# A change to a kernel

A Trainium2 kernel in raw Bass. Each change is traced through the code before it is run; then its result is given, and at the end why.

## The inputs

From the reference program:

~~~python
kernel_name = 'mk_cond_seq_d4_seqx_r4_98c09a'
~~~

The reference program's inputs, by name, type and shape:

~~~text
x: float32 [2, 1024, 256]
cond_1024: float32 [2, 256]
L0_cond_attention_weights: float32 [256, 16]
L0_cond_temperature: float32 [1, 1, 16]
L0_cond_values: float32 [256, 16, 64]
L0_cond_operator: float32 [1024, 256]
L0_cond_ff1: float32 [512, 256]
L0_cond_ff1_bias: float32 [1, 1, 256]
L0_cond_ff2: float32 [256, 256]
L0_cond_ff2_bias: float32 [1, 1, 256]
L0_cond_ln_gamma: float32 [256]
L0_cond_ln_beta: float32 [256]
L1_cond_norm1_w: float32 [256]
L1_cond_film1_w: float32 [256, 512]
L1_cond_film1_b: float32 [512]
L1_cond_q_w: float32 [256, 256]
L1_cond_q_b: float32 [256]
L1_cond_k_w: float32 [256, 256]
L1_cond_k_b: float32 [256]
L1_cond_v_w: float32 [256, 256]
L1_cond_v_b: float32 [256]
L1_cond_proj_w: float32 [256, 256]
L1_cond_proj_b: float32 [256]
L1_cond_norm2_w: float32 [256]
L1_cond_film2_w: float32 [256, 512]
L1_cond_film2_b: float32 [512]
L1_cond_mlp_w1: float32 [256, 1024]
L1_cond_mlp_b1: float32 [1024]
L1_cond_mlp_w2: float32 [1024, 256]
L1_cond_mlp_b2: float32 [256]
L2_cond_ln_g: float32 [256]
L2_cond_ln_b: float32 [256]
L2_cond_Wg: float32 [256, 256]
L2_cond_bg: float32 [256]
L2_cond_Wb: float32 [256, 256]
L2_cond_bb: float32 [256]
L2_cond_Wqkv: float32 [768, 256]
L2_cond_bqkv: float32 [768]
L2_cond_Wp: float32 [256, 256]
L2_cond_bp: float32 [256]
L2_cond_W1: float32 [1024, 256]
L2_cond_b1: float32 [1024]
L2_cond_W2: float32 [256, 1024]
L2_cond_b2: float32 [256]
L3_cond_W_ada: float32 [256, 256]
L3_cond_b_ada: float32 [256]
L3_cond_ln1_g: float32 [256]
L3_cond_ln1_b: float32 [256]
L3_cond_Wqkv: float32 [3072, 256]
L3_cond_qn_g: float32 [64]
L3_cond_qn_b: float32 [64]
L3_cond_kn_g: float32 [64]
L3_cond_kn_b: float32 [64]
L3_cond_Wout: float32 [256, 1024]
L3_cond_mlp_g: float32 [256]
L3_cond_mlp_b: float32 [256]
L3_cond_Wgate: float32 [8, 256]
L3_cond_fc1s: float32 [8, 1024, 256]
L3_cond_b1s: float32 [8, 1024]
L3_cond_fc2s: float32 [8, 256, 1024]
L3_cond_b2s: float32 [8, 256]
~~~

## The kernel

This version passes the check below. Parts that the changes do not touch are left out, as marked.

~~~python
from contextlib import ExitStack
import concourse.bass as bass
from concourse import mybir
F32 = mybir.dt.float32
BF16 = mybir.dt.bfloat16
F32R = mybir.dt.float32r
U32 = mybir.dt.uint32
I32 = mybir.dt.int32
ALU = mybir.AluOpType
ACT = mybir.ActivationFunctionType
AX = mybir.AxisListType
P = 128
# ... lines 13 to 22 left out
CAP = B * S // E
# ... lines 24 to 27 left out
    def sem(self, name):
        self.held.append(self.nc.alloc_semaphore(name=name))
        return self.held[-1]
# ... lines 31 to 36 left out
class Stage:
# ... lines 38 to 44 left out
    def sb(self, name, shape, dt=F32):
        return self.ctx.enter_context(self.nc.sbuf_tensor(f"{self.name}_{name}", shape, dt))
    def ps(self, name, shape=(P, C), dt=F32):
        return self.ctx.enter_context(self.nc.psum_tensor(f"{self.name}_{name}", list(shape), dt))
    def sem(self, name):
        return self.sems.sem(f"{self.name}_{name}")
# ... lines 51 to 190 left out
class CentredWeights:
# ... lines 192 to 212 left out
    def pool_centre(self, pool, k):
# ... lines 214 to 224 left out
        pool.tensor_tensor(qk, qk, self.mean[:, :].unsqueeze(2).broadcast_to([P, 2 * H, self.HD]),
                           ALU.subtract).then_inc(self.centred, 1)
        pool.wait_ge(self.centred, k + 1)
        for i in range(3):
# ... lines 229 to 232 left out
            pool.tensor_tensor(lo, self.raw[:, at], hi.bitcast(F32), ALU.subtract).then_inc(self.rest, 1)
def layer0(nc, sems, g, x, w, w1, w2, w3, nt):
    EPS_ATT, EPS_LN = 1e-30, 1e-6
    FT = H * 64 // P
    with Stage(nc, sems, "l0") as s:
# ... lines 238 to 246 left out
        b1 = s.sb("b1", [P, KF])
# ... lines 248 to 286 left out
        def _(sp):
# ... lines 288 to 297 left out
            sp.dma_start(b1[:, :], w["b1"].rearrange("a b (k p) -> p (a b k)", p=P), allow_slow_non_contiguous=True).then_inc(wload, 16)
# ... lines 299 to 311 left out
        def _(pool):
# ... lines 313 to 335 left out
            def lo_rows(c):
                cc = slice(c * C, (c + 1) * C)
                pool.wait_ge(attr, c + 1)
                pool.tensor_tensor(rhl[32:32 + H, c % 2, :], att[:, cc], rhl[0:H, c % 2, :].bitcast(F32), ALU.subtract).then_inc(los, 1)
# ... lines 340 to 347 left out
            for k in range(KF):
                pool.wait_ge(whi, k + 1)
                pool.tensor_tensor(val[1][:, k, :], val32[:, k, :], val[0][:, k, :].bitcast(F32), ALU.subtract).then_inc(vlo, 1)
            for c in range(NC):
# ... lines 352 to 362 left out
                for j in range(FT):
# ... lines 364 to 366 left out
                    pool.tensor_tensor(ap[1][:, n % 3, :], aT[:, n % 2, :], ap[0][:, n % 3, :].bitcast(F32),
                                       ALU.subtract).then_inc(alo, 1)
# ... lines 369 to 376 left out
        def _(act):
# ... lines 378 to 391 left out
            for b in range(B):
                act.wait_ge(attmax, b + 1)
                for c in range(S // C):
                    act.activation(att[:, b * S + c * C:b * S + (c + 1) * C], scores[b * 2 + c][0:H, :], ACT.Exp,
                                   bias=nbias[:, b:b + 1], scale=temp[:, 0:1]).then_inc(attexp, 1)
                if b == 0:
# ... lines 398 to 401 left out
                    for m in range(KF):
                        act.activation(hbias[:, m, :], bank[3][:, m * B:(m + 1) * B], ACT.Identity,
                                       bias=b1[:, m:m + 1]).then_inc(vecd, 1)
# ... lines 405 to 414 left out
            for c in range(NC):
# ... lines 416 to 433 left out
                for m in range(KF):
                    act.wait_ge(f1s, c * KF + m + 1)
                    act.activation(r1[:, m, :], bank[4 + m][:, :], ACT.Relu, bias=hbias[:, m, b:b + 1]).then_inc(f1c, 1)
# ... lines 437 to 565 left out
        def _(dve):
# ... lines 567 to 575 left out
            def csum_lo(c):
                dve.wait_ge(chi, (c + 1) * KF)
                for k in range(KF):
                    dve.tensor_tensor(cp[1][:, k, :], csum[:, k, c * C:(c + 1) * C], cp[0][:, k, :].bitcast(F32),
                                      ALU.subtract).then_inc(clo, 1)
# ... lines 581 to 621 left out
            dve.tensor_tensor(rhl[32:32 + H, 0, :], att[:, 0:C], rhl[0:H, 0, :].bitcast(F32), ALU.subtract).then_inc(los, 1)
            maxima(1)
            for h in range(2):
# ... lines 625 to 627 left out
                dve.tensor_tensor(op[1][:, at, :], merged[:, at, :], op[0][:, at, :].bitcast(F32), ALU.subtract).then_inc(olo, 1)
# ... lines 629 to 637 left out
            def layernorm(c):
                dve.wait_ge(rstds, c + 1)
                for tt in range(c * TC, (c + 1) * TC):
                    dve.tensor_scalar(X[:, tt, :], res[:, tt, :], mv[:, tt, 0:1], rstd[:, tt:tt + 1],
                                      ALU.subtract, ALU.mult).then_inc(lnd, 1)
# ... lines 643 to 691 left out
class NormTurn:
# ... lines 693 to 733 left out
    def dve_norm(self, dve, c):
# ... lines 735 to 737 left out
        for t in range(TC):
            tt = c * TC + t
            slot = self.slot(c, t)
            if self.mean:
                ins = dve.tensor_scalar(slot, self.X[:, tt, :], self.mv[:, tt, 0:1], self.rstd[:, tt:tt + 1],
                                        ALU.subtract, ALU.mult)
# ... lines 744 to 755 left out
    def act_scale(self, act, c):
        b = c * C // S
        for kf in range(KF):
            act.wait_ge(self.turned, c * KF + kf + 1)
            act.activation(self.out[:, c % self.bufs, kf, :], self.banks[kf][:, :], ACT.Identity,
                           bias=self.shift[:, kf, b:b + 1], scale=self.gain[:, kf, b:b + 1]).then_inc(self.ready, 1)
    def wait_ready(self, eng, c):
        eng.wait_ge(self.ready, (c + 1) * KF)
class CarriedNorm(NormTurn):
# ... lines 765 to 782 left out
    def act_scale_parts(self, act, c):
# ... lines 784 to 786 left out
        for kf in range(KF):
            act.wait_ge(self.turned, c * KF + kf + 1)
            for to, sem in ((self.out[:, c % self.bufs, kf, :], self.written), (self.parts[0][:, c % self.bufs, kf, :], self.ready)):
                act.activation(to, self.banks[kf][:, :], ACT.Identity, bias=self.shift[:, kf, b:b + 1],
                               scale=self.gain[:, kf, b:b + 1]).then_inc(sem, 1)
    def split_low(self, eng, c):
        for kf in range(KF):
            eng.wait_ge(self.ready, c * KF + kf + 1)
            eng.tensor_tensor(self.parts[1][:, c % self.bufs, kf, :], self.out[:, c % self.bufs, kf, :],
                              self.parts[0][:, c % self.bufs, kf, :].bitcast(F32), ALU.subtract).then_inc(self.split, 1)
# ... lines 797 to 803 left out
def layer1_qkv(nc, sems, g, w, norm):
    with Stage(nc, sems, "l1qkv") as s:
# ... lines 806 to 830 left out
        def _(act):
# ... lines 832 to 838 left out
            for k in range(KF):
                act.activation(bvr[:, k, :], g["ident"][:, :], ACT.Identity, bias=bvc[:, k:k + 1], scale=0.0).then_inc(bvx, 1)
            act.wait_ge(wvs, 1)
            act.activation(wv[:, :, :], bank[6][:, :], ACT.Copy).then_inc(wvd, 1)
            def qk(c):
                for n, (bias, sc) in enumerate(((bqs, SC), (bk, 1.0))):
                    for m in range(KF):
# ... lines 846 to 848 left out
                        act.activation(full[:, n * KF + m, :], bank[2 + n * KF + m][:, :], ACT.Identity,
                                       bias=bias[:, m:m + 1], scale=sc).then_inc(qkc, 1)
# ... lines 851 to 899 left out
        def _(dve):
# ... lines 901 to 912 left out
            for i in range(TC):
                dve.scalar_tensor_tensor(X[:, last + i, :], X[:, last + i, :], mv[:, i, 0:1], g["l0_gam"],
                                         ALU.subtract, ALU.mult).then_inc(gained0, 1)
# ... lines 916 to 944 left out
        def _(pool):
            for c in range(NC):
                for i in range(2 * KF):
                    pool.wait_ge(qkh, c * 4 + i + 1)
                    pool.tensor_tensor(qk_part(1, c, i), full[:, i, :], qk_part(0, c, i).bitcast(F32),
                                       ALU.subtract).then_inc(qkl, 1)
                for t in range(TC):
                    tt = c * TC + t
                    pool.wait_ge(vh, tt + 1)
                    pool.tensor_tensor(g["vp"][1][:, tt, :], vf[:, t, :], g["vp"][0][:, tt, :].bitcast(F32),
                                       ALU.subtract).then_inc(vl, 1)
def layer1_attention(nc, sems, g, w, nt):
    with Stage(nc, sems, "l1att") as s:
# ... lines 958 to 1020 left out
        def _(dve):
            def empty(t):
                for half in range(2):
                    dve.wait_ge(his, 2 * t + half + 1)
                    dve.tensor_tensor(place(1, t, half), ring[half][:, :].rearrange("p (k q) -> p k q", k=TC),
                                      place(0, t, half).bitcast(F32), ALU.subtract).then_inc(emptied, 1)
# ... lines 1027 to 1048 left out
        def _(act):
# ... lines 1050 to 1056 left out
            for t in range(T + 1):
                if t >= 1:
                    high(t - 1)
                if t < T:
# ... lines 1061 to 1063 left out
                    act.activation(prob[:, t % 2, :], score[t % 2][:, :], ACT.Exp, bias=nmax[:, t:t + 1],
# ... lines 1065 to 1067 left out
def layer1_mlp(nc, sems, g, w, w2nd, norm, nxt):
    F = 4 * D // P
    with Stage(nc, sems, "l1mlp") as s:
        X = g["X"]
        w1, w2 = s.sb("w1", [P, KF, 4 * D]), s.sb("w2", [P, F, D])
        b1, b2 = s.sb("b1", [P, F]), s.sb("b2", [P, D])
        xb = s.sb("xb", [P, T, D])
        y = s.sb("y", [P, 4, C])
        yp = [s.sb(f"y_{n}", [P, 2, F, C], F32R) for n in ("hi", "lo")]
        w1p = [s.sb(f"w1_{n}", [P, KF, 4 * D], F32R) for n in ("hi", "lo")]
        w2p = [s.sb(f"w2_{n}", [P, F, D], F32R) for n in ("hi", "lo")]
# ... lines 1079 to 1081 left out
        xbs, ups, upc, yhs, yls, downs, downc, whs, wls, xhs, xls = (s.sem(n) for n in (
            "bias_added", "up_sum", "gelu", "gelu_hi", "gelu_lo", "down_sum", "down_added", "weights_hi", "weights_lo",
# ... lines 1084 to 1092 left out
        def _(sp):
            sp.dma_start(w1[:, :, C:], w["w1"].rearrange("(k p) n -> p k n", p=P)[:, :, C:]).then_inc(wloaded[0], 16)
            sp.dma_start(w2[:, :, :], w["w2"].rearrange("(k p) n -> p k n", p=P)).then_inc(wloaded[1], 16)
            sp.dma_start(b1[:, :], columns(w["b1"]), allow_slow_non_contiguous=True).then_inc(loaded, 16)
# ... lines 1097 to 1104 left out
        def _(pool):
            pool.wait_ge(loaded, 32)
            for c in range(NC):
                if c >= 2:
                    pool.wait_ge(downs, (c - 1) * 2)
                for j in range(F):
                    n = c * F + j
                    pool.wait_ge(yhs, n + 1)
                    pool.tensor_tensor(yp[1][:, c % 2, j, :], y[:, n % 4, :], yp[0][:, c % 2, j, :].bitcast(F32),
                                       ALU.subtract).then_inc(yls, 1)
# ... lines 1115 to 1117 left out
        def _(act):
# ... lines 1119 to 1129 left out
            for c in range(NC):
# ... lines 1131 to 1133 left out
                for j in range(F):
                    n = c * F + j
# ... lines 1136 to 1138 left out
                    if n >= 4:
                        act.wait_ge(yls, n - 3)
                    act.activation(y[:, n % 4, :], bank[2 + n % 4][:, :], ACT.Gelu, bias=b1[:, j:j + 1]).then_inc(upc, 1)
# ... lines 1142 to 1144 left out
        def _(pe):
            nt.pe_turn(pe, 0)
            def down(c):
                pe.wait_ge(yls, (c + 1) * F)
# ... lines 1149 to 1151 left out
                for t in range(TC):
                    for j in range(F):
                        for i, (a, b) in enumerate(PASSES):
                            mm = pe.matmul(bank[6 + t // 2][:, (t % 2) * D:(t % 2 + 1) * D],
                                           yp[a][:, c % 2, j, t * P:(t + 1) * P], w2p[b][:, j, :],
                                           start=j == 0 and i == 0, stop=j == F - 1 and i == 2)
                    if t % 2:
                        mm.then_inc(downs, 1)
            for c in range(NC):
# ... lines 1161 to 1163 left out
                for j in range(F):
                    n = c * F + j
                    if n == 0 or n == F // 2:
# ... lines 1167 to 1179 left out
        def _(dve):
            def split(c):
                nt.wait_ready(dve, c)
                if c >= 2:
                    dve.wait_ge(ups, (c - 1) * F)
                for kf in range(KF):
                    dve.tensor_copy(xp[0][:, c % 2, kf, :], nt.out[:, c % 2, kf, :]).then_inc(xhs, 1)
                for kf in range(KF):
                    dve.wait_ge(xhs, c * KF + kf + 1)
                    dve.tensor_tensor(xp[1][:, c % 2, kf, :], nt.out[:, c % 2, kf, :], xp[0][:, c % 2, kf, :].bitcast(F32),
                                      ALU.subtract).then_inc(xls, 1)
            def residual(c):
                for t in range(c * TC, (c + 1) * TC):
                    dve.wait_ge(xbs, t + 1)
                    dve.wait_ge(downs, t // 2 + 1)
                    dve.tensor_tensor(X[:, t, :], bank[6 + t % TC // 2][:, (t % 2) * D:(t % 2 + 1) * D], xb[:, t, :],
                                      ALU.add).then_inc(downc, 1)
            def low(quads, made):
                for q in quads:
                    src, hi, lo = quarters[q]
                    dve.wait_ge(whs, q + 1)
                    dve.tensor_tensor(lo, src, hi.bitcast(F32), ALU.subtract).then_inc(made, 1)
# ... lines 1202 to 1206 left out
            for c in range(NC):
                for j in range(F):
                    n = c * F + j
# ... lines 1210 to 1213 left out
                    if c >= 2 and j == 0:
                        dve.wait_ge(downs, (c - 1) * 2)
                    dve.tensor_copy(yp[0][:, c % 2, j, :], y[:, n % 4, :]).then_inc(yhs, 1)
# ... lines 1217 to 1233 left out
class Heads:
# ... lines 1235 to 1278 left out
        for sem, value in self.pending:
# ... lines 1280 to 1377 left out
    def act_program(self, act):
# ... lines 1379 to 1382 left out
        def exponents(g):
# ... lines 1384 to 1387 left out
            act.activation(self.prob[:, q, :], self.score[g % 2][:, :], ACT.Exp, bias=self.nmax[:, q:q + 1],
# ... lines 1389 to 1414 left out
class NarrowPairs:
# ... lines 1416 to 1480 left out
        for sem, value in self.pending:
# ... lines 1482 to 1568 left out
    def dve_program(self, dve):
        for m in self.TURNS:
            for k in range(TB):
# ... lines 1572 to 1581 left out
                if tr == TB - 1:
# ... lines 1583 to 1588 left out
                    dve.tensor_tensor(parts[:, :, 1, :], nm, parts[:, :, 0, :].bitcast(F32), ALU.subtract).then_inc(self.split, 1)
# ... lines 1590 to 1610 left out
        for sem, value in self.pending:
# ... lines 1612 to 1644 left out
def layer2_qkv(nc, sems, g, w, norm):
    HD = D // H
    with Stage(nc, sems, "l2qkv") as s:
# ... lines 1648 to 1690 left out
        def _(pool):
            for k in range(KF):
                pool.wait_ge(whs, k + 1)
                pool.tensor_tensor(wparts[1][:, k], wv_[:, k], wparts[0][:, k].bitcast(F32), ALU.subtract).then_inc(wls, 1)
# ... lines 1695 to 1701 left out
        def _(act):
# ... lines 1703 to 1705 left out
            def qk(c):
                for n in range(4):
# ... lines 1708 to 1711 left out
                    act.activation(full[:, c % 2, n, :], bank[2 + n][:, :], ACT.Identity,
                                   bias=bc[:, m, i:i + 1]).then_inc(fulls, 1)
# ... lines 1714 to 1759 left out
        def _(dve):
# ... lines 1761 to 1763 left out
            def split(c):
# ... lines 1765 to 1767 left out
                for n in range(4):
# ... lines 1769 to 1771 left out
                    dve.tensor_tensor(lo[:, c % 2, n, :], full[:, c % 2, n, :], hi[:, c % 2, n, :].bitcast(F32),
                                      ALU.subtract).then_inc(los, 1)
# ... lines 1774 to 1802 left out
class HeadsToTokens:
# ... lines 1804 to 1815 left out
    def pool_split(self, pool, i):
# ... lines 1817 to 1819 left out
        pool.tensor_tensor(self.parts[1][:, at], self.wT[:, at], self.parts[0][:, at].bitcast(F32), ALU.subtract).then_inc(self.split, 1)
def project_out(nc, sems, g, name, o):
    J, W = o.J, 32
    with Stage(nc, sems, name) as s:
# ... lines 1824 to 1907 left out
        def _(dve):
            def low(c):
                for j in range(J):
# ... lines 1911 to 1913 left out
                    dve.tensor_tensor(parts[1][:, c % 2, j, :], o.raw[:, c % 2, j, :], parts[0][:, c % 2, j, :].bitcast(F32),
                                      ALU.subtract).then_inc(los, 1)
# ... lines 1916 to 2006 left out
class TokensL2:
# ... lines 2008 to 2050 left out
    def act_root(self, act, c):
        cs = slice(c * TC, (c + 1) * TC)
        act.wait_ge(self.inverse, c + 1 - self.nt.OWN)
        act.activation(self.rstd[:, cs], self.mv[:, cs, 1], ACT.Sqrt, bias=self.nt.eps_tile[:, 0:1]).then_inc(self.root, 1)
# ... lines 2055 to 2058 left out
    def dve_centre(self, dve, c, temp):
        for t in range(TC):
            tt = c * TC + t
            dve.scalar_tensor_tensor(temp(t), self.X[:, tt, :], self.mv[:, tt, 0:1],
                                     self.g["rgain2"][:, tt // TB, :], ALU.subtract, ALU.mult).then_inc(self.scaled, 1)
# ... lines 2064 to 2104 left out
class NormTurnParts(CarriedNorm):
# ... lines 2106 to 2115 left out
    def act_root(self, act, c):
        act.wait_ge(self.inverse, c + 1 - self.OWN)
        ts = slice(c * TC, (c + 1) * TC)
        act.activation(self.rstd[:, ts], self.mv[:, ts, 1], ACT.Sqrt, bias=self.eps_tile[:, 0:1]).then_inc(self.root, 1)
# ... lines 2120 to 2130 left out
    def act_scale(self, act, c):
# ... lines 2132 to 2134 left out
        for kf in range(KF):
            act.wait_ge(self.turned, c * KF + kf + 1)
            for to, sem in ((self.out[:, c % self.bufs, kf, :], self.written), (self.parts[0][:, c % self.bufs, kf, :], self.ready)):
                act.activation(to, self.banks[kf][:, :], ACT.Identity, bias=self.shift[:, kf, b:b + 1],
                               scale=self.gain[:, kf, b:b + 1]).then_inc(sem, 1)
    def dve_split(self, dve, c):
        for kf in range(KF):
            dve.wait_ge(self.written, c * KF + kf + 1)
            dve.wait_ge(self.ready, c * KF + kf + 1)
            dve.tensor_tensor(self.parts[1][:, c % self.bufs, kf, :], self.out[:, c % self.bufs, kf, :],
                              self.parts[0][:, c % self.bufs, kf, :].bitcast(F32), ALU.subtract).then_inc(self.split, 1)
    def wait_split(self, eng, c):
        eng.wait_ge(self.split, (c + 1) * KF)
def layer3_qkv(nc, sems, g, w, o, l2, norm):
    HD, W = 64, H * 64
    OUT, LATER = {1: 2, 5: 3}, {2: 1, 7: 2, 11: 3}
    with Stage(nc, sems, "l3qkv") as s:
# ... lines 2152 to 2244 left out
        def _(act):
# ... lines 2246 to 2251 left out
            for tt in range(T):
# ... lines 2253 to 2275 left out
                act.activation(rstd[:, tt % 2, :], ss[:, tt % 2, :], ACT.Sqrt, bias=heps[:, 0:1], scale=1.0 / HD).then_inc(root, 1)
# ... lines 2277 to 2335 left out
        def _(pool):
            pool.memset(heps[:, :], 1e-5).then_inc(epsd, 1)
            for tt in range(T):
# ... lines 2339 to 2341 left out
                for i in range(2):
# ... lines 2343 to 2345 left out
                    pool.tensor_tensor(lo[:, i, :], full[:, i, :], hi[:, i, :].bitcast(F32), ALU.subtract).then_inc(los, 1)
class ExpertWeights:
    F = 4 * D // P
    QW = 4
    def __init__(self, nc, sems, sb, w):
        self.w = w
        F = self.F
        self.n1, self.n2 = sb("moe_n1", [P, 2, KF * 4 * D]), sb("moe_n2", [P, 2, F * D])
        self.w1T = [sb(f"moe_w1T_{n}", [P, 2, KF * 4 * D], F32R) for n in ("hi", "lo")]
        self.w2T = [sb(f"moe_w2T_{n}", [P, 2, F * D], F32R) for n in ("hi", "lo")]
# ... lines 2356 to 2361 left out
        dst, src = ((self.n1, "fc1T"), (self.n2, "fc2T"))[m]
        to = dst[:, e % 2, :].rearrange("p (k n) -> p k n", n=self.w[src].shape[2])
        sp.dma_start(to, self.w[src][e, :, :].rearrange("(k p) n -> p k n", p=P)).then_inc(self.loaded[m][e % 2], 16)
    def round_high(self, act, e, m, q):
        if q == 0:
            act.wait_ge(self.loaded[m][e % 2], 16 * (e // 2 + 1))
        act.activation(self.place(0, e, m, q), self.raw(e, m, q), ACT.Copy).then_inc(self.high[m], 1)
    def low(self, eng, e, m, q):
        eng.wait_ge(self.high[m], e * self.QW + q + 1)
        eng.tensor_tensor(self.place(1, e, m, q), self.raw(e, m, q), self.place(0, e, m, q).bitcast(F32),
                          ALU.subtract).then_inc(self.split[m], 1)
    def wait_split(self, eng, e, m):
        eng.wait_ge(self.split[m], (e + 1) * self.QW)
    def raw(self, e, m, q):
        return (self.n1, self.n2)[m][:, e % 2, q * C:(q + 1) * C]
    def place(self, part, e, m, q):
        return (self.w1T, self.w2T)[m][part][:, e % 2, q * C:(q + 1) * C]
def layer3_experts(nc, sems, g, w, out, ew):
    VALS = 6
    OHS = 2 * T
    STEPS = 15
    AHEAD, FIRST = 3, 2
    F, QW = ew.F, ew.QW
    PAIRS = F // 2
    with Stage(nc, sems, "choose") as s:
        X, ident = g["X"], g["ident"]
        bank = [s.ps(f"bank{i}") for i in range(6)]
        lb, cb = s.ps("logits"), s.ps("counts")
        y, spare = s.sb("y", [P, F, CAP]), s.sb("spare", [P, 2, KF * 2 * CAP])
        xn = s.sb("xn", [P, T, D])
        rstd, nmean = g["token_rstd"], g["token_nmean"]
        lg = s.sb("lg", [P, T, E])
        mx, tot = s.sb("mx", [P, T]), s.sb("tot", [P, T])
        gate = s.sb("gate", [P, E, T])
        same, below, tmp = s.sb("same", [P, P]), s.sb("below", [P, P]), s.sb("tmp", [P, P])
        sames, belows = s.sb("same_rounded", [P, P], F32R), s.sb("below_rounded", [P, P], F32R)
        G, gt, eq, rank, sel, pos = (s.sb(n, [P, P]) for n in ("G", "gt", "eq", "rank", "sel", "pos"))
        hit = spare[:, 0, 0:3 * P].rearrange("p (j q) -> p j q", j=3)
        zero = s.sb("zero", [P, P])
        cnt, off, need = s.sb("cnt", [P, 2], F32R), s.sb("off", [P, 4]), s.sb("need", [P, 1])
        chosen = s.sb("chosen", [P, 1])
        cnts, digit = s.sb("cnts", [P, 4], F32R), s.sb("digit", [P, 4], U32)
        cur, cand, keep = s.sb("cur", [P, 1], U32), s.sb("cand", [P, 4], U32), s.sb("keep", [P, 4])
        posT = s.sb("posT", [P, E * T])
        slots = s.sb("slots", [P, P], BF16)
        above, posm = eq, gt
        valh = s.sb("val_halves", [P, E, T, CT, VALS], BF16)
        val = s.sb("val", [P, E, T, VALS], BF16)
        rest = s.sb("rest", [P, E, T])
        oh = s.sb("onehot", [P, OHS, P], BF16)
        part = s.sb("part", [P, 2, CT, VALS])
        (exped, summed, normed, made, ch, counts, cntd, gturned, posd, ohd, picked, vald,
         stored, split, rounded) = (s.sem(n) for n in (
# ... lines 2415 to 2421 stand in the diff
        tok = xn[:, 0:3 * CT, :].rearrange("p (u h) d -> p u h d", u=3)
        gT = spare[:, 0, :].rearrange("p (u k c) -> p u k c", u=2, k=KF)
        gp = [s.sb(f"gT_{n}", [P, 2, KF, CAP], F32R) for n in ("hi", "lo")]
        res = spare[:, 1, :].rearrange("p (u h d) -> p u h d", u=2, h=CT)
        yp = [s.sb(f"y_{n}", [P, 2, F, CAP], F32R) for n in ("hi", "lo")]
        tb, db = bank[0], bank[1]
        ub = [bank[4], bank[5], lb]
        bl = s.sem("biases_loaded")
        gl = [s.sem(f"gathered{i}") for i in range(3)]
        (tturned, gts, ghs, gls, yhs, yls, ups, gelus, downs, biased, gated, scattered) = (s.sem(n) for n in (
            "tokens_turned", "tokens_scaled", "tokens_hi", "tokens_lo", "y_hi", "y_lo", "up_sum", "gelu", "down_sum", "biased", "gated", "scattered"))
        block = s.block()
        @block.sync
        def _(sp):
            ov = out.rearrange("(t p) d -> p t d", p=P)
            for m in range(2):
                ew.load(sp, 0, m)
            sp.dma_start(ov, X[:, :, :]).then_inc(stored, 16)
            for m in range(2):
                ew.load(sp, 1, m)
            sp.wait_ge(normed, T)
            sp.dma_start(g["tokn"].rearrange("(t p) d -> p t d", p=P), xn[:, :, :]).then_inc(stored, 16)
            for e in range(E):
                sp.dma_start(b1[:, e, :], columns(w["b1"][e, :]), allow_slow_non_contiguous=True).then_inc(bl, 16)
            for m in range(2):
                ew.load(sp, 2, m)
            sp.wait_ge(stored, 32)
            for e in range(E):
                sp.dma_start(b2[:, e, :], rows(w["b2"][e, :])).then_inc(bl, 16)
            ew.load(sp, 3, 0)
            for e in range(3, E):
                if e + 1 < E:
                    ew.load(sp, e + 1, 0)
                ew.load(sp, e, 1)
        @block.gpsimd
        def _(pool):
            pool.memset(tmp[:, :], 1.0).then_inc(made, 1)
            pool.wait_ge(made, 1)
            v = tmp[:, :].rearrange("p (e t) -> p e t", e=E)
            pool.affine_select(out=v, in_=v, compare_op=ALU.is_ge, fill=0.0, base=0, pattern=[[-T, E], [0, T]],
                               channel_multiplier=1).then_inc(made, 1)
            pool.wait_ge(made, 2)
            pool.affine_select(out=same[:, :].rearrange("p (e t) -> p e t", e=E), in_=v, compare_op=ALU.is_ge, fill=0.0,
                               base=T - 1, pattern=[[T, E], [0, T]], channel_multiplier=-1).then_inc(made, 1)
            pool.wait_ge(made, 3)
            pool.affine_select(out=below[:, :], in_=same[:, :], compare_op=ALU.is_ge, fill=0.0, base=-1,
                               pattern=[[1, P]], channel_multiplier=-1).then_inc(made, 1)
            pool.tensor_copy(sames[:, :], same[:, :]).then_inc(rounded, 1)
            pool.wait_ge(made, 4)
            pool.tensor_copy(belows[:, :], below[:, :]).then_inc(rounded, 1)
            pool.iota(slots[:, :], pattern=[[1, P]], base=0, channel_multiplier=0,
                      allow_small_or_imprecise_dtypes=True).then_inc(made, 1)
            vv = val[:, :, :, :]
            pool.iota(vv[:, :, :, 0], pattern=[[0, E], [0, T]], base=0, channel_multiplier=1,
                      allow_small_or_imprecise_dtypes=True).then_inc(made, 1)
            pool.wait_ge(made, 6)
            pool.iota(vv[:, :, :, 1], pattern=[[0, E], [P, T]], base=0, channel_multiplier=0,
                      allow_small_or_imprecise_dtypes=True).then_inc(made, 1)
            pool.wait_ge(made, 7)
            pool.memset(vv[:, :, :, 5], 0.0).then_inc(made, 1)
            pool.wait_ge(made, 8)
            pool.wait_ge(summed, 1)
            pool.tensor_copy(vv[:, :, :, 2], gate[:, :, :]).then_inc(split, 1)
            pool.wait_ge(split, 1)
            pool.tensor_tensor(rest[:, :, :], gate[:, :, :], vv[:, :, :, 2], ALU.subtract).then_inc(split, 1)
            pool.wait_ge(split, 2)
            pool.tensor_copy(vv[:, :, :, 3], rest[:, :, :]).then_inc(split, 1)
            pool.wait_ge(split, 3)
            pool.tensor_tensor(rest[:, :, :], rest[:, :, :], vv[:, :, :, 3], ALU.subtract).then_inc(split, 1)
            pool.wait_ge(split, 4)
            pool.tensor_copy(vv[:, :, :, 4], rest[:, :, :]).then_inc(vald, 1)
            for e in range(2):
                for m in range(2):
                    for q in range(QW):
                        ew.low(pool, e, m, q)
            def gather(e):
                u = e % 3
                pool.wait_ge(indexed, e + 1)
                if e >= 3:
                    pool.wait_ge(tturned, e - 2)
                for h in range(CT):
                    pool.indirect_dma_start(tok[:, u, h, :], None, g["tokn"],
                                            bass.IndirectOffsetOnAxis(ap=idx[:, e, h:h + 1], axis=0)).then_inc(gl[u], 16)
            def scatter(e):
                pool.wait_ge(gated, (e + 1) * CT)
                if e >= 1:
                    pool.wait_ge(scattered, 16 * e * CT)
                for h in range(CT):
                    pool.indirect_dma_start(out, bass.IndirectOffsetOnAxis(ap=idx[:, e, h:h + 1], axis=0),
                                            res[:, e % 2, h, :], None, compute_op=ALU.add).then_inc(scattered, 16)
            pool.wait_ge(stored, 32)
            gather(0)
            gather(1)
# ... lines 2515 to 2524 stand in the diff
            pool.wait_ge(scattered, 16 * E * CT)
        @block.tensor
        def _(pe):
            pe.wait_ge(summed, 1)
            pe.transpose(bank[0][:, 0:P], gate[:, :, :].rearrange("p e t -> p (e t)"), ident[:, :]).then_inc(gturned, 1)
            pe.wait_ge(rounded, 2)
            for n in range(STEPS):
                pe.wait_ge(counts, n + 1)
                pe.matmul(cb[:, 0:4], sames[:, :], cnts[:, :], start=True, stop=True).then_inc(cntd, 1)
            pe.wait_ge(counts, STEPS + 2)
            pe.matmul(cb[:, 0:2], sames[:, :], cnt[:, :], start=True, stop=True)
            pe.matmul(cb[:, 2:4], belows[:, :], cnt[:, :], start=True, stop=True).then_inc(cntd, 1)
            pe.wait_ge(counts, STEPS + 3)
            pe.matmul(cb[:, 0:1], below[:, :], chosen[:, :], start=True, stop=True).then_inc(cntd, 1)
            pe.wait_ge(posd, 1)
            pe.transpose(bank[1][:, 0:P], pos[:, :], ident[:, :]).then_inc(posd, 1)
            def pick(e, t):
                n = e * T + t
                pe.wait_ge(ohd, n + 1)
                if t == 0:
                    pe.wait_ge(halved, 2 * (e + 1))
                pe.matmul(bank[2 + e % 2][:, e * CT * VALS:(e + 1) * CT * VALS], oh[:, n % OHS, :],
                          valh[:, e, t, :, :], start=t == 0, stop=t == T - 1).then_inc(picked, 1)
            for e in range(AHEAD):
                for t in range(T):
                    pick(e, t)
            def tokens(e):
                pe.wait_ge(gl[e % 3], 16 * CT * (e // 3 + 1))
                if e >= 1:
                    pe.wait_ge(gts, e * KF)
                for kf in range(KF):
                    for h in range(CT):
                        mm = pe.transpose(tb[:, kf * CAP + h * P:kf * CAP + (h + 1) * P],
                                          tok[:, e % 3, h, kf * P:(kf + 1) * P], ident[:, :])
                mm.then_inc(tturned, 1)
            def up(e):
                pe.wait_ge(gls, (e + 1) * KF)
                ew.wait_split(pe, e, 0)
                for q in range(PAIRS):
                    if q == 2 and e + 1 < E:
# ... lines 2565 to 2571 stand in the diff
                            for p_, (a, b) in enumerate(PASSES):
                                mm = pe.matmul(ub[n % 3][:, i * CAP:(i + 1) * CAP],
                                               ew.w1T[a][:, e % 2, kf * 4 * D + j * P:kf * 4 * D + (j + 1) * P],
                                               gp[b][:, e % 2, kf, :], start=kf == 0 and p_ == 0,
                                               stop=kf == KF - 1 and p_ == 2)
                    mm.then_inc(ups, 1)
                    if e + AHEAD < E:
                        for t in range(q * T // PAIRS, (q + 1) * T // PAIRS):
                            pick(e + AHEAD, t)
            def down(e):
                pe.wait_ge(yls, (e + 1) * F)
                ew.wait_split(pe, e, 1)
                if e >= 1:
                    pe.wait_ge(biased, e * CT)
                for h in range(CT):
                    for j in range(F):
                        for p_, (a, b) in enumerate(PASSES):
                            mm = pe.matmul(db[:, h * D:(h + 1) * D], yp[a][:, e % 2, j, h * P:(h + 1) * P],
                                           ew.w2T[b][:, e % 2, j * D:(j + 1) * D], start=j == 0 and p_ == 0,
                                           stop=j == F - 1 and p_ == 2)
                mm.then_inc(downs, 1)
            tokens(0)
            for e in range(E):
                up(e)
                if e >= 1:
                    down(e - 1)
            down(E - 1)
        @block.scalar
        def _(act):
            act.wait_ge(exped, 1)
            act.activation(lg[:, :, :], lg[:, :, :], ACT.Exp).then_inc(exped, 1)
            for t in range(T):
                act.activation(xn[:, t, :], X[:, t, :], ACT.Identity, bias=nmean[:, t:t + 1],
                               scale=rstd[:, t:t + 1]).then_inc(normed, 1)
            for e in range(2):
                for m in range(2):
                    for q in range(QW):
                        ew.round_high(act, e, m, q)
            def tokens(e):
                act.wait_ge(tturned, e + 1)
                if e >= 2:
                    act.wait_ge(gls, (e - 1) * KF)
                    act.wait_ge(ups, (e - 1) * PAIRS)
                for kf in range(KF):
                    for to, sem in ((gT[:, e % 2, kf, :], gts), (gp[0][:, e % 2, kf, :], ghs)):
                        act.activation(to, tb[:, kf * CAP:(kf + 1) * CAP], ACT.Identity,
                                       bias=g["mlpb"][:, kf:kf + 1], scale=g["mlpg"][:, kf:kf + 1]).then_inc(sem, 1)
            tokens(0)
            act.wait_ge(bl, 16 * 2 * E)
            for e in range(E):
                for q in range(PAIRS):
                    act.wait_ge(ups, e * PAIRS + q + 1)
                    for j in (2 * q, 2 * q + 1):
                        if e >= 1:
# ... lines 2626 to 2636 stand in the diff
                        if q < 2 and 2 <= e + 1 < E:
                            ew.round_high(act, e + 1, 0, 2 * q + i)
                        if q >= 2 and e >= 2:
                            ew.round_high(act, e, 1, 2 * (q - 2) + i)
        @block.vector
        def _(dve):
            n = [0]
            def step(ins):
                n[0] += 1
                ins.then_inc(ch, 1)
                dve.wait_ge(ch, n[0])
            lv = g["logits"][:, :, :]
            step(dve.tensor_reduce(mx[:, :], lv, AX.X, ALU.max))
            dve.tensor_tensor(lg[:, :, :], lv, mx[:, :].unsqueeze(2).broadcast_to([P, T, E]), ALU.subtract).then_inc(exped, 1)
            dve.wait_ge(exped, 2)
            step(dve.tensor_reduce(tot[:, :], lg[:, :, :], AX.X, ALU.add))
            step(dve.reciprocal(tot[:, :], tot[:, :]))
            dve.tensor_tensor(gate[:, :, :].rearrange("p e t -> p t e"), lg[:, :, :],
                              tot[:, :].unsqueeze(2).broadcast_to([P, T, E]), ALU.mult).then_inc(summed, 1)
            dve.memset(zero[:, :], 0.0)
            dve.memset(cnts[:, :].bitcast(F32), float(CAP))
            dve.memset(cur[:, :], 0)
            for j in range(4):
                ins = dve.memset(digit[:, j:j + 1], j)
            step(ins)
            dve.wait_ge(gturned, 1)
            step(dve.tensor_copy(G[:, :], bank[0][:, 0:P]))
            for k in range(STEPS):
                step(dve.scalar_tensor_tensor(cand[:, :], digit[:, :], 2 * (STEPS - 1 - k), cur[:, 0:1].broadcast_to([P, 4]),
                                              ALU.logical_shift_left, ALU.bitwise_or))
                for j in range(1, 4):
                    ins = dve.tensor_scalar(hit[:, j - 1, :], G[:, :], cand[:, j:j + 1].bitcast(F32), 0.0, ALU.is_ge, ALU.add,
                                            accum_out=cnts[:, j:j + 1])
                ins.then_inc(counts, 1)
                dve.wait_ge(cntd, k + 1)
                step(dve.scalar_tensor_tensor(keep[:, :], cb[:, 0:4], float(CAP), cand[:, :].bitcast(F32), ALU.is_ge, ALU.mult))
                step(dve.tensor_reduce(cur[:, :].bitcast(F32), keep[:, :], AX.X, ALU.max))
            kth = cur[:, 0:1].bitcast(F32)
            dve.tensor_scalar(gt[:, :], G[:, :], kth, 0.0, ALU.is_gt, ALU.add, accum_out=cnt[:, 0:1]).then_inc(counts, 1)
            dve.tensor_scalar(eq[:, :], G[:, :], kth, 0.0, ALU.is_equal, ALU.add, accum_out=cnt[:, 1:2]).then_inc(counts, 1)
            dve.wait_ge(cntd, STEPS + 1)
            step(dve.tensor_copy(off[:, :], cb[:, 0:4]))
            step(dve.tensor_scalar(need[:, :], off[:, 0:1], -1.0, float(CAP), ALU.mult, ALU.add))
            step(dve.tensor_tensor_scan(rank[:, :], eq[:, :], zero[:, :], off[:, 3:4], ALU.add, ALU.add))
            step(dve.scalar_tensor_tensor(rank[:, :], rank[:, :], need[:, 0:1], eq[:, :], ALU.is_le, ALU.mult))
            step(dve.tensor_tensor(sel[:, :], gt[:, :], rank[:, :], ALU.add))
            dve.tensor_reduce(chosen[:, :], sel[:, :], AX.X, ALU.add).then_inc(counts, 1)
            dve.wait_ge(cntd, STEPS + 2)
            step(dve.tensor_copy(off[:, 0:1], cb[:, 0:1]))
            step(dve.tensor_tensor_scan(rank[:, :], sel[:, :], zero[:, :], off[:, 0:1], ALU.add, ALU.add))
            step(dve.tensor_tensor(rank[:, :], rank[:, :], sel[:, :], ALU.mult))
            dve.tensor_scalar(pos[:, :], rank[:, :], -1.0, None, ALU.add).then_inc(posd, 1)
            dve.wait_ge(posd, 2)
            step(dve.tensor_copy(posT[:, :], bank[1][:, 0:P]))
            dve.wait_ge(made, 5)
            step(dve.tensor_scalar(above[:, :], posT[:, :], float(P), -float(P), ALU.is_ge, ALU.mult))
            step(dve.tensor_tensor(posm[:, :], posT[:, :], above[:, :], ALU.add))
            dve.wait_ge(vald, 1)
            def halve(e):
                at = posT[:, e * T:(e + 1) * T].unsqueeze(2).broadcast_to([P, T, VALS])
                for half, op in ((0, ALU.is_lt), (1, ALU.is_ge)):
                    dve.scalar_tensor_tensor(valh[:, e, :, half, :], at, float(P), val[:, e, :, :], op, ALU.mult).then_inc(halved, 1)
            def onehots(e, t0, t1):
                for m in range(e * T + t0, e * T + t1):
                    if m >= OHS:
                        dve.wait_ge(picked, m - OHS + 1)
                    dve.tensor_scalar(oh[:, m % OHS, :], slots[:, :], posm[:, m:m + 1], None, ALU.is_equal).then_inc(ohd, 1)
            def mark(e):
                halve(e)
                onehots(e, 0, T)
            def indices(e):
                p_ = part[:, e % 2, :, :]
                dve.wait_ge(picked, (e + 1) * T)
                step(dve.tensor_copy(p_, bank[2 + e % 2][:, e * CT * VALS:(e + 1) * CT * VALS].rearrange("p (h a) -> p h a", h=CT)))
                dve.tensor_reduce(cgate[:, e, :], p_[:, :, 2:5], AX.X, ALU.add)
                dve.tensor_tensor(idx[:, e, :], p_[:, :, 0], p_[:, :, 1], ALU.add).then_inc(indexed, 1)
            mark(0)
            for e in range(1, AHEAD):
                halve(e)
                onehots(e, 0, FIRST)
                indices(e - 1)
                onehots(e, FIRST, T)
            indices(AHEAD - 1)
            def tokens(e):
                for kf in range(KF):
                    dve.wait_ge(gts, e * KF + kf + 1)
                    dve.wait_ge(ghs, e * KF + kf + 1)
                    if kf == 0 and e >= 2:
                        dve.wait_ge(ups, (e - 1) * PAIRS)
                    dve.tensor_tensor(gp[1][:, e % 2, kf, :], gT[:, e % 2, kf, :], gp[0][:, e % 2, kf, :].bitcast(F32),
                                      ALU.subtract).then_inc(gls, 1)
            def gated_result(e):
                u = e % 2
                dve.wait_ge(downs, e + 1)
                dve.wait_ge(bl, 16 * 2 * E)
                if e >= 2:
                    dve.wait_ge(scattered, 16 * CT * (e - 1))
                for h in range(CT):
                    dve.tensor_tensor(res[:, u, h, :], db[:, h * D:(h + 1) * D], b2[:, e, :], ALU.add).then_inc(biased, 1)
                for h in range(CT):
                    dve.wait_ge(biased, e * CT + h + 1)
                    dve.tensor_scalar(res[:, u, h, :], res[:, u, h, :], cgate[:, e, h:h + 1], None, ALU.mult).then_inc(gated, 1)
            tokens(0)
            mark(AHEAD)
            for e in range(E):
# ... lines 2742 to 2753 stand in the diff
                        if q >= 2 and e >= 2:
                            ew.low(dve, e, 1, 2 * (q - 2) + i)
                if e + AHEAD + 1 < E:
                    mark(e + AHEAD + 1)
                if e >= 1:
                    gated_result(e - 1)
            gated_result(E - 1)
SHORT = {
    0: dict(aw="attention_weights", temp="temperature", val="values", opT="operator", ff1="ff1", b1="ff1_bias",
            ff2="ff2", b2="ff2_bias", gam="ln_gamma", bet="ln_beta"),
    1: dict(n1w="norm1_w", f1w="film1_w", f1b="film1_b", qw="q_w", qb="q_b", kw="k_w", kb="k_b", vwT="v_w", vb="v_b",
            pw="proj_w", pb="proj_b", n2w="norm2_w", f2w="film2_w", f2b="film2_b", w1="mlp_w1", b1="mlp_b1",
            w2="mlp_w2", b2="mlp_b2"),
    2: dict(lng="ln_g", lnb="ln_b", WgT="Wg", bg="bg", WbT="Wb", bb="bb", WqkvT="Wqkv", bqkv="bqkv", WpT="Wp", bp="bp"),
    3: dict(WadaT="W_ada", bada="b_ada", l1g="ln1_g", l1b="ln1_b", WqkvT="Wqkv", qng="qn_g", qnb="qn_b", kng="kn_g",
            knb="kn_b", WoutT="Wout", mlpg="mlp_g", mlpb="mlp_b", WgateT="Wgate", fc1T="fc1s", b1="b1s", fc2T="fc2s",
            b2="b2s"),
}
def build(nc, d, out):
    w = [{short: d[f"L{i}_cond_{name}"] for short, name in SHORT[i].items()} for i in range(4)]
    for x in w:
        x["cond"] = d["cond_1024"]
    rows_out = out.rearrange("b s d -> (b s) d")
    def dram(name, shape):
        return nc.dram_tensor(name, shape, F32).ap()
    with ExitStack() as always:
        def sb(ctx, name, shape, dt=F32):
            g[name] = ctx.enter_context(nc.sbuf_tensor(name, shape, dt))
        g = {}
        sb(always, "X", [P, T, D])
        sb(always, "ident", [P, P])
        sb(always, "condT", [P, KF, B])
        sb(always, "gain", [P, 2, KF, B])
        sb(always, "shift", [P, 2, KF, B])
        for name, shape in (("mlpg", [P, KF]), ("mlpb", [P, KF]), ("headln", [P, 4]), ("gain2", [P, KF, B]),
                            ("shift2", [P, KF, B]), ("gain3", [P, KF, B]), ("shift3", [P, KF, B]), ("wgateT", [P, KF * E]),
                            ("cgate", [P, E, CT])):
            sb(always, name, shape)
        sb(always, "idx", [P, E, CT], U32)
        sb(always, "logits", [P, T, E])
        for name in ("token_rstd", "token_nmean"):
            sb(always, name, [P, T])
        g["q2k2"] = [dram(n, (B * H, 2, D // H, S)) for n in ("l2_q", "l2_k")]
        o2 = dram("l2_heads_out", (B * H, D // H, S)), dram("l2_heads_sums", (B * H, S))
        g["inverses"] = dram("l2_heads_inverse_sums", (B * H, S))
        g["q3k3"] = [dram(n, (2, B * H, 64, S)) for n in ("l3_q", "l3_k")]
        g["v3"] = dram("l3_v", (B, TB, P, H * 64))
        o3 = dram("l3_heads_out", (B * H, 64, S))
        g["tokn"] = dram("tokens_normed", (B * S, D))
        with ExitStack() as layer2:
            for name, shape in (("rgain2", [P, B, D]), ("rshift2", [P, B, D])):
                sb(layer2, name, shape)
            sb(layer2, "carry", [P, KF * B * S])
# ... lines 2807 to 2859 left out
        with Semaphores(nc) as sems:
            with ExitStack() as c1:
                ew = ExpertWeights(nc, sems, lambda n, shape, dt=F32: c1.enter_context(nc.sbuf_tensor(n, shape, dt)), w[3])
                layer3_experts(nc, sems, g, w[3], rows_out, ew)
# ... lines 2864 to 2879 left out
~~~

## The check

Each version is built for the chip and then run in the instruction-level simulator with its race detector on. The run must end, and the outputs must be finite and agree with the reference within bounds. A version can fail by a data race, a semaphore race, a deadlock, NaN or inf, wrong values, a read of memory that it has not written, or a refusal by the build. The simulator fills memory that was never written with NaN and refuses most reads of bytes that still belong to an earlier tile.

## Change 1, to the kernel above

~~~diff
--- before.py
+++ after.py
@@ -2415,7 +2415,6 @@
              "exp", "gates_made", "normed", "masks_made", "chain",
              "counted", "counts_summed", "gates_turned", "pos_turned", "onehots", "picked", "values", "stored",
              "gate_parts", "masks_rounded"))
-        yodd = s.sem("y_hi_odd")
         indexed, halved = s.sem("indexed"), s.sem("values_by_half")
         idx, cgate = g["idx"], g["cgate"]
         b1, b2 = s.sb("b1", [P, E, F]), xn[:, T - E:T, :]
@@ -2515,10 +2514,6 @@
             for e in range(E):
                 if e + 2 < E:
                     gather(e + 2)
-                for j in range(F):
-                    pool.wait_ge(yodd if j % 2 else yhs, e * PAIRS + j // 2 + 1)
-                    pool.tensor_tensor(yp[1][:, e % 2, j, :], y[:, j, :], yp[0][:, e % 2, j, :].bitcast(F32),
-                                       ALU.subtract).then_inc(yls, 1)
                 if e >= 1:
                     scatter(e - 1)
             scatter(E - 1)
@@ -2565,7 +2560,7 @@
                         tokens(e + 1)
                     n = e * PAIRS + q
                     if n >= 3:
-                        pe.wait_ge(yodd, n - 2)
+                        pe.wait_ge(yhs, 2 * (n - 2))
                     for i in range(2):
                         j = q * 2 + i
                         for kf in range(KF):
@@ -2626,11 +2621,10 @@
                             act.wait_ge(yls, (e - 1) * F + j + 1)
                         up_sum = ub[(e * PAIRS + q) % 3][:, (j % 2) * CAP:(j % 2 + 1) * CAP]
                         act.activation(y[:, j, :], up_sum, ACT.Gelu_apprx_tanh, bias=b1[:, e, j:j + 1]).then_inc(gelus, 1)
-                        if j % 2:
-                            if e >= 2 and q == 0:
-                                act.wait_ge(downs, e - 1)
-                            act.activation(yp[0][:, e % 2, j, :], up_sum, ACT.Gelu_apprx_tanh,
-                                           bias=b1[:, e, j:j + 1]).then_inc(yodd, 1)
+                        if e >= 2 and j == 0:
+                            act.wait_ge(downs, e - 1)
+                        act.activation(yp[0][:, e % 2, j, :], up_sum, ACT.Gelu_apprx_tanh,
+                                       bias=b1[:, e, j:j + 1]).then_inc(yhs, 1)
                     if q == 2 and e + 1 < E:
                         tokens(e + 1)
                     for i in range(2):
@@ -2742,12 +2736,19 @@
                 if e >= 2:
                     dve.wait_ge(downs, e - 1)
                 for q in range(PAIRS):
-                    dve.wait_ge(gelus, e * F + 2 * q + 1)
-                    dve.tensor_tensor(yp[0][:, e % 2, 2 * q, :], y[:, 2 * q, :], y[:, 2 * q, :], ALU.max).then_inc(yhs, 1)
+                    for j in (2 * q, 2 * q + 1):
+                        dve.wait_ge(gelus, e * F + j + 1)
+                        dve.wait_ge(yhs, e * F + j + 1)
+                        dve.tensor_tensor(yp[1][:, e % 2, j, :], y[:, j, :], yp[0][:, e % 2, j, :].bitcast(F32),
+                                          ALU.subtract).then_inc(yls, 1)
                     if q == 0 and e >= 1 and e + AHEAD - 1 < E:
                         indices(e + AHEAD - 1)
                     if q == 2 and e + 1 < E:
                         tokens(e + 1)
+                    if q == 0 and e == 1:
+                        ew.wait_split(dve, 1, 0)
+                    if q == 2 and e == 2:
+                        ew.wait_split(dve, 1, 1)
                     for i in range(2):
                         if q < 2 and 2 <= e + 1 < E:
                             ew.low(dve, e + 1, 0, 2 * q + i)
~~~

### Trace

1. The hunks, in order.
- H1 drops semaphore `yodd`.
- H2 removes from the gpsimd expert loop the `yhs`/`yodd` waits and the subtraction into `yp[1]` that incremented `yls`.
- H3 changes PE's reuse wait for `ub[n % 3]` from `yodd >= n-2` to `yhs >= 2*(n-2)`.
- H4 makes ScalarE write `yp[0]` for every j, incrementing `yhs`, with the `downs` wait at j == 0 for e >= 2.
- H5 makes VectorE do the subtraction for both j of a pair, incrementing `yls`. It adds `wait_split(dve, 1, 0)` at e=1, q=0 and `wait_split(dve, 1, 1)` at e=2, q=2, and drops the VectorE `ALU.max` copy.

2. Names and sizes for H1. The `yhs`, `yls` and `gelus` names are still created in the twelve-name tuple. The printed uses of `yodd` were the pool loop, the PE wait and the ScalarE increment, and all three are replaced. No buffer grows. The bank slices `kf*CAP` and `h*D` fit D = 256 with CAP = 256, so F = 8 and PAIRS = 4. The loop has q = 0..3, and both q-specific waits are reached.

3. H3: does `2*(n-2)` cover every reader of the bank? Pair n-3 is read by four activations: for each j, `gelus` first and then `yhs`. After pair 0, `yhs` is 2. For n = 3 the wait is 2; for n = 4 it is 4 (pair 1); for n = 11 (e=2, q=3) it is 18, which is pairs 0..8. The last increment comes from the last reader of pair n-3, and ScalarE is strict FIFO, so the earlier reads precede it. VectorE no longer waits to produce `yhs`, so only ScalarE increments it. No other increment can meet these waits. PE writes bank n%3 while ScalarE reads other pairs' banks, so no bank is shared at one time.

4. H4: may `yp[0][:, e % 2, j, :]` be overwritten? At e = 0 and 1 the slots are fresh. At e = 2, j = 0 `act.wait_ge(downs, e - 1)` asks for 1, so `down(0)` has ended. `down(0)` began with `yls >= 8`, so VectorE's subtractions of e=0, which also read that slot, had ended. At e = 3 the wait is 2, with `down(1)` in slot 1. Can this wait block forever? PE issues `up(1)`, `down(0)`, `up(2)`, and ScalarE reaches it after `ups >= 9`, which lies behind `down(0)`. It is already met. The F32R output of an activation is the form the odd columns used, with the same operands.

5. H5, operands of the subtraction. `y[:, j, :]` is written under `gelus`, whose count e*F+j+1 is waited for. `yp[0]` is waited for under `yhs` with the same count. Both are one increment per j in order: e=0, j=0 gives 1 and 1; e=1, j=5 gives 14 and 14. Both inputs and the output are SBUF tensors over all 128 partitions, so start quadrants agree. VectorE subtractions with F32R output already appear in `tokens`.

6. Is the slot of `yp[1]` free? The kept lines `if e >= 2: dve.wait_ge(downs, e - 1)` stand before the q loop, so `down(e-2)` has finished reading it. For `y`, ScalarE at e >= 1 waits `yls >= (e-1)*F + j + 1` before overwriting column j. VectorE now increments in exactly that order: e=1, j=0 waits 1; e=1, j=7 waits 8. PE's `yls >= (e+1)*F` in `down` counts 8 per expert, still right. One producer only, since the pool loop lost its increments.

7. What did the removed pool block order? The pool had finished its `ew.low` calls for e = 0, 1 before any `yls`. Could VectorE's increments of `split[0]` for expert 2 now mingle with the pool's first eight? VectorE's first `low(dve, 2, 0, 0)` is at e=1, q=0, behind the new wait for `split[0] >= 8`, all of it the pool's. For m = 1 the first is at e=2, q=2, i=0, behind `split[1] >= 8`. PE's waits for 4 and 8 can therefore be met only by pool increments. The waits in the left-out load lines count the same semaphores; they are not visible, but the order of increments to them is unchanged.

8. Weight slot reuse. `low(dve, 2, 0, q)` writes w1T low slot 0, read by `up(0)`. It waits `high[0]`, which ScalarE increments after `ups >= 5`, so `up(0)` is over. For m = 1 at e=2, `high[1]` follows ScalarE's `downs >= 1`, so `down(0)` is over.

9. The pool runs further ahead now. `gather(e+2)` writes `tok` slot (e+2)%3. At e=1 it is gather(3), waiting `indexed >= 4` and `tturned >= 1`; the latter means PE finished transposing slot 0, and PE had passed its `gl[0]` wait before that. So `gl[0]` gets no early second round. Gather(5) waits `tturned >= 3`, the same for slot 2. `scatter(e)` waits `gated` and the earlier `scattered` count, so its increments stay ordered, and `res` reuse is held by VectorE's `scattered` wait. Both guards are explicit and none passed through `yls`.

10. Deadlock at e=0. PE up(0) q=0..2 need no `yhs`; q=3 needs 2, given by ScalarE after `ups >= 1`. At q=2 PE first runs `tokens(1)`, needing `gl[1]`, from gather(1), issued before the pool loop. VectorE at q=2 waits `yhs >= 6`, issued by ScalarE before its own `tokens(1)`, so VectorE's `tokens(1)` follows and `gls` reaches 2*KF for `up(1)`.

11. Deadlock in a middle trip, e=2. VectorE q=0 waits `gelus` and `yhs` 18, then `indices(4)`, which needs `picked` of expert 4. PE picked it in up(1), fed by mark(4) at the end of VectorE's e=0. VectorE's tail does mark(6), then `gated_result(1)`, needing `downs >= 2` from `down(1)`, issued after `up(2)`. `up(2)` picks expert 5, marked at the end of VectorE's e=1. `down(1)` needs `yls >= 16`, done in e=1, and `split[1] >= 8`, the pool's. ScalarE's e=2 needs only `yls` up to 16. No cycle. In `gated_result(2)` the wait is for scatter(0), issued in pool trip 1 after gather(3), whose index comes from VectorE e=1, q=0.

12. Last trip. With e = E-1 there are no gathers, marks or tokens. VectorE finishes `yls = E*F`, PE runs `down(E-1)`, and `gated_result(E-1)` feeds the pool's last scatter. The new split waits need only the pool's early work, which precedes gather(0), so they are met already.

13. Another order that might have hung on the pool: `cgate` is written by `indices` with no increment of its own, read in `gated_result`. The next VectorE instruction increments `indexed`, and the gather, transpose, matmul and `downs` chain leads back to VectorE. The pool's gather still waits `indexed`, so the chain survives.

14. Weighing. Values stay equivalent: the high part is the F32R rounding of the same Gelu for all j and the low part is its exact remainder. The riskiest access is VectorE taking over `split` increments without the pool's `yls` chain, closed by `ew.wait_split(dve, 1, 0)` and its m = 1 counterpart. Next is PE's reuse of `ub`, closed by `yhs >= 2*(n-2)`. The forecast is that the version passes.

Verdict before the run: it passes the check (chance of passing: 93 in 100).

### Result

The version passed the check. It also gave the right result on a Trainium2 chip.

## Why change 1 passed

A near version failed with a semaphore race:

~~~text
SemaphoreRace: DVE (I-28137) increments semaphore 107:moe_w2_lo from 8 to 9 and is not ordered after SP (I-25853)'s wait for it >= 8, which can be met by Pool (I-25922) (incremented it to 5), Pool (I-25924) (incremented it to 6), Pool (I-25926) (incremented it to 7), Pool (I-25928) (incremented it to 8) and also by Pool (I-25922) (incremented it to 5), Pool (I-25924) (incremented it to 6), Pool (I-25926) (incremented it to 7) and this update: on hardware the wait may pass after either.
~~~

From that version to this one:

~~~diff
--- before.py
+++ after.py
@@ -2746,4 +2746,8 @@
                     if q == 2 and e + 1 < E:
                         tokens(e + 1)
+                    if q == 0 and e == 1:
+                        ew.wait_split(dve, 1, 0)
+                    if q == 2 and e == 2:
+                        ew.wait_split(dve, 1, 1)
                     for i in range(2):
                         if q < 2 and 2 <= e + 1 < E:
~~~

The riskiest place is the shared count `split[1]` (`moe_w2_lo`). The pool adds its first 8 increments in the `ew.low` loop for experts 0 and 1, and VectorE adds the 9th at e=2, q=2.

In the kernel before the change the pool also made the `yls` increments, after those `ew.low` calls. `down(0)` waited for `yls` >= 8, and VectorE waited at e=2 for `downs` >= 1, so VectorE came after the pool. The change moves `yls` to VectorE and breaks that chain. Before `down(0)`, PE asks only for `split[1]` >= 4, and its wait for 8 stands in `down(1)`, issued after `up(2)`.

The near version lacked the split waits. Its message names VectorE's increment from 8 to 9 against SP's wait >= 8, which pool increments 5, 6, 7 plus VectorE's could also meet. SP's wait is in left-out lines; likely it guards a reload of `n2`. `ew.wait_split(dve, 1, 1)` puts all 8 pool increments before VectorE's first. The rule comes from the message: a wait must not be satisfiable by a different set of increments that includes one ordered neither after the wait nor after the increments it counted.

The m=0 wait looks redundant: `up(1)` already waits for `split[0]` >= 8 before the sums that lead to `gelus` 9. Dropping it alone was not run.

The trace in hindsight. The forecast was right. Step 7 decided it: it asked what the removed pool block had ordered and closed the mixing of increments with the two new waits, >= 8 on each semaphore. Step 7 left the SP waits open as left-out lines; the message shows one, for `moe_w2_lo` >= 8, and the simulator pass settles that race for the checker. Step 2's CAP = 256 rests on sizes in left-out lines.

To carry over. When work that carried a completion count moves from one engine to another, check each semaphore that both engines increment: the old count may have been the only thing ordering the first engine's increments before the second's, and a third engine's wait may depend on it.
